# Mid-kernel layer norm between the two graph layers: a smaller first part, early normalising interleaved with the gates, and a new ScalarE/VectorE split of tiles

A Trainium2 kernel in raw Bass, reviewed for correctness before it was run.

## The reference

~~~python
import numpy as np
import jax
import jax.numpy as jnp
def _softmax(x, axis=-1):
    return jax.nn.softmax(x, axis=axis)
def _gelu(x):
    return jax.nn.gelu(x, approximate=True)
def _silu(x):
    return jax.nn.silu(x)
def _sigmoid(x):
    return jax.nn.sigmoid(x)
def _layernorm(x, axis=-1, eps=1e-05):
    m = jnp.mean(x, axis=axis, keepdims=True)
    v = jnp.var(x, axis=axis, keepdims=True)
    return (x - m) / jnp.sqrt(v + eps)
def _scatter_add(tgt, idx, src, axis=0):
    return tgt.at[idx].add(src)
def _segment_sum(src, seg, n):
    return jax.ops.segment_sum(src, seg, n)
kernel_name = 'mk_gnn_preln_d2_gnn_r32_ae26cc'
def setup_inputs(seed: int=0):
    np.random.seed(seed)
    _w = jnp.asarray
    def _rec_inputs():
        import jax
        import jax.numpy as jnp
        _gk = jax.random.key(seed)
        x = -0.000202 + 1 * jax.random.normal(jax.random.fold_in(_gk, 1), (3125, 160), jnp.float32)
        _s = jax.random.randint(jax.random.fold_in(_gk, 2), (50000,), 0, 3125, jnp.int32)
        _d = jax.random.randint(jax.random.fold_in(_gk, 3), (50000,), 0, 3125, jnp.int32)
        _loop = jnp.arange(3125, dtype=jnp.int32)
        src = jnp.concatenate([_s, _d, _loop])
        dst = jnp.concatenate([_d, _s, _loop])
        _o = jnp.argsort(dst, stable=True)
        src = src[_o]
        dst = dst[_o]
        edge_attr_4 = 0.0012443 + 1.0001 * jax.random.normal(jax.random.fold_in(_gk, 12), (103125, 4), jnp.float32)
        edge_attr_64 = 0.000127647 + 1.00004 * jax.random.normal(jax.random.fold_in(_gk, 13), (103125, 64), jnp.float32)
        node_vec1 = jax.random.uniform(jax.random.fold_in(_gk, 15), (3125, 1), jnp.float32, 0.0, 1)
        return (x, src, dst, edge_attr_4, edge_attr_64, node_vec1)
    x, src, dst, edge_attr_4, edge_attr_64, node_vec1 = _rec_inputs()
    def _L0_gnn_setup():
        import jax, jax.numpy as jnp
        import numpy as np
        N, E = (1250, 20000)
        S_IN, V_IN = (64, 32)
        S_MID, V_MID = (96, 128)
        S_OUT, V_OUT = (96, 32)
        R = 64
        FC_HID = 64
        W_NUMEL = 64 + 64 + 32 + 32 + 32
        NUM_NEIGHBORS = 16.0
        def _inv(d):
            return 1.0 / jnp.sqrt(jnp.float32(d))
        def _forward(node_features, node_attr, edge_attr, edge_scalars, lin1_ws, lin1_wv, fc_w1, fc_w2, sc_ws, sc_wv, lin2_ws, lin2_wv, edge_src, edge_dst):
            n = node_features.shape[0]
            s = node_features[:, :S_IN]
            v = node_features[:, S_IN:].reshape(n, V_IN, 3)
            a = node_attr
            sc_s = s @ sc_ws * a * _inv(S_IN)
            sc_v = jnp.einsum('nci,cd->ndi', v, sc_wv) * a[:, :, None] * _inv(V_IN)
            h_s = s @ lin1_ws * a * _inv(S_IN)
            h_v = jnp.einsum('nci,cd->ndi', v, lin1_wv) * a[:, :, None] * _inv(V_IN)
            hid = jax.nn.silu(edge_scalars @ fc_w1 * _inv(R))
            w = hid @ fc_w2 * _inv(FC_HID)
            w1, w2, w3, w4, w5 = jnp.split(w, [64, 128, 160, 192], axis=-1)
            es = h_s[edge_src]
            ev = h_v[edge_src]
            e0 = edge_attr[:, :1]
            e1 = edge_attr[:, 1:4]
            m_s1 = w1 * es * e0
            m_s2 = w4 * jnp.einsum('eci,ei->ec', ev, e1) * _inv(3)
            m_v1 = (w2 * es)[:, :, None] * e1[:, None, :]
            m_v2 = w3[:, :, None] * ev * e0[:, :, None]
            m_v3 = w5[:, :, None] * jnp.cross(ev, e1[:, None, :]) * _inv(2)
            mid_s = jnp.concatenate([m_s1, m_s2], axis=-1)
            mid_v = jnp.concatenate([m_v1, m_v2, m_v3], axis=1)
            inv_nn = 1.0 / jnp.sqrt(jnp.float32(NUM_NEIGHBORS))
            agg_s = jax.ops.segment_sum(mid_s, edge_dst, num_segments=n) * inv_nn
            agg_v = jax.ops.segment_sum(mid_v, edge_dst, num_segments=n) * inv_nn
            o_s = agg_s @ lin2_ws * a * _inv(S_MID)
            o_v = jnp.einsum('nci,cd->ndi', agg_v, lin2_wv) * a[:, :, None] * _inv(V_MID)
            pre_s = sc_s + o_s
            pre_v = sc_v + o_v
            scalars = jax.nn.silu(pre_s[:, :64])
            gates = jax.nn.sigmoid(pre_s[:, 64:96])
            gated = gates[:, :, None] * pre_v
            return jnp.concatenate([scalars, gated.reshape(n, 3 * V_OUT)], axis=-1)
        key = jax.random.key(seed)
        ks = jax.random.split(key, 13)
        return {'node_features': jax.random.normal(ks[0], (N, S_IN + 3 * V_IN), jnp.float32), 'node_attr': jnp.ones((N, 1), jnp.float32), 'edge_src': jax.random.randint(ks[1], (E,), 0, N), 'edge_dst': jax.random.randint(ks[2], (E,), 0, N), 'edge_attr': jax.random.normal(ks[3], (E, 4), jnp.float32), 'edge_scalars': jax.random.normal(ks[4], (E, R), jnp.float32), 'lin1_ws': jax.random.normal(ks[5], (S_IN, S_IN), jnp.float32), 'lin1_wv': jax.random.normal(ks[6], (V_IN, V_IN), jnp.float32), 'fc_w1': jax.random.normal(ks[7], (R, FC_HID), jnp.float32), 'fc_w2': jax.random.normal(ks[8], (FC_HID, W_NUMEL), jnp.float32), 'sc_ws': jax.random.normal(ks[9], (S_IN, S_OUT), jnp.float32), 'sc_wv': jax.random.normal(ks[10], (V_IN, V_OUT), jnp.float32), 'lin2_ws': jax.random.normal(ks[11], (S_MID, S_OUT), jnp.float32), 'lin2_wv': jax.random.normal(ks[12], (V_MID, V_OUT), jnp.float32)}
    _L0_gnn_all = _L0_gnn_setup()
    _L0_gnn_in = {k: v for k, v in _L0_gnn_all.items() if k in ('lin1_ws', 'lin1_wv', 'fc_w1', 'fc_w2', 'sc_ws', 'sc_wv', 'lin2_ws', 'lin2_wv')}
    del _L0_gnn_all
    def _L1_gnn_setup():
        import jax, jax.numpy as jnp
        import numpy as np
        N, E = (50000, 25000)
        MUL0, MUL1 = (64, 32)
        D = MUL0 + 3 * MUL1
        INV3 = float(1.0 / np.sqrt(3.0))
        INV6 = float(1.0 / np.sqrt(6.0))
        C0 = float(1.0 / np.sqrt(MUL0 + MUL1))
        C1 = float(np.sqrt(3.0 / (MUL0 + 2 * MUL1)))
        LIN_S = float(1.0 / np.sqrt(MUL0))
        LIN_V = float(1.0 / np.sqrt(MUL1))
        key = jax.random.key(seed)
        ks = jax.random.split(key, 10)
        x = jax.random.normal(ks[0], (N, D), dtype=jnp.float32)
        sh = jax.random.normal(ks[1], (E, 4), dtype=jnp.float32)
        edge_index = jax.random.randint(ks[2], (2, E), 0, N, dtype=jnp.int64)
        W1 = jax.random.normal(ks[3], (MUL0, MUL0), dtype=jnp.float32)
        W2 = jax.random.normal(ks[4], (MUL1, MUL0), dtype=jnp.float32)
        W3 = jax.random.normal(ks[5], (MUL0, MUL1), dtype=jnp.float32)
        W4 = jax.random.normal(ks[6], (MUL1, MUL1), dtype=jnp.float32)
        W5 = jax.random.normal(ks[7], (MUL1, MUL1), dtype=jnp.float32)
        Ws = jax.random.normal(ks[8], (MUL0, MUL0), dtype=jnp.float32)
        Wv = jax.random.normal(ks[9], (MUL1, MUL1), dtype=jnp.float32)
        return {'x': x, 'sh': sh, 'W1': W1, 'W2': W2, 'W3': W3, 'W4': W4, 'W5': W5, 'Ws': Ws, 'Wv': Wv, 'edge_index': edge_index}
    _L1_gnn_all = _L1_gnn_setup()
    _L1_gnn_in = {k: v for k, v in _L1_gnn_all.items() if k in ('W1', 'W2', 'W3', 'W4', 'W5', 'Ws', 'Wv')}
    del _L1_gnn_all
    return {'x': x, 'src': src, 'dst': dst, 'edge_attr_4': edge_attr_4, 'edge_attr_64': edge_attr_64, 'node_vec1': node_vec1, 'L0_gnn_lin1_ws': _L0_gnn_in['lin1_ws'], 'L0_gnn_lin1_wv': _L0_gnn_in['lin1_wv'], 'L0_gnn_fc_w1': _L0_gnn_in['fc_w1'], 'L0_gnn_fc_w2': _L0_gnn_in['fc_w2'], 'L0_gnn_sc_ws': _L0_gnn_in['sc_ws'], 'L0_gnn_sc_wv': _L0_gnn_in['sc_wv'], 'L0_gnn_lin2_ws': _L0_gnn_in['lin2_ws'], 'L0_gnn_lin2_wv': _L0_gnn_in['lin2_wv'], 'L1_gnn_W1': _L1_gnn_in['W1'], 'L1_gnn_W2': _L1_gnn_in['W2'], 'L1_gnn_W3': _L1_gnn_in['W3'], 'L1_gnn_W4': _L1_gnn_in['W4'], 'L1_gnn_W5': _L1_gnn_in['W5'], 'L1_gnn_Ws': _L1_gnn_in['Ws'], 'L1_gnn_Wv': _L1_gnn_in['Wv']}
def reference(x, src, dst, edge_attr_4, edge_attr_64, node_vec1, L0_gnn_lin1_ws, L0_gnn_lin1_wv, L0_gnn_fc_w1, L0_gnn_fc_w2, L0_gnn_sc_ws, L0_gnn_sc_wv, L0_gnn_lin2_ws, L0_gnn_lin2_wv, L1_gnn_W1, L1_gnn_W2, L1_gnn_W3, L1_gnn_W4, L1_gnn_W5, L1_gnn_Ws, L1_gnn_Wv):
    import jax
    import jax.numpy as jnp
    def _L0_gnn_ref(node_features, node_attr, edge_src, edge_dst, edge_attr, edge_scalars, lin1_ws, lin1_wv, fc_w1, fc_w2, sc_ws, sc_wv, lin2_ws, lin2_wv):
        import jax, jax.numpy as jnp
        import numpy as np
        N, E = (1250, 20000)
        S_IN, V_IN = (64, 32)
        S_MID, V_MID = (96, 128)
        S_OUT, V_OUT = (96, 32)
        R = 64
        FC_HID = 64
        W_NUMEL = 64 + 64 + 32 + 32 + 32
        NUM_NEIGHBORS = 16.0
        def _inv(d):
            return 1.0 / jnp.sqrt(jnp.float32(d))
        def _forward(node_features, node_attr, edge_attr, edge_scalars, lin1_ws, lin1_wv, fc_w1, fc_w2, sc_ws, sc_wv, lin2_ws, lin2_wv, edge_src, edge_dst):
            n = node_features.shape[0]
            s = node_features[:, :S_IN]
            v = node_features[:, S_IN:].reshape(n, V_IN, 3)
            a = node_attr
            sc_s = s @ sc_ws * a * _inv(S_IN)
            sc_v = jnp.einsum('nci,cd->ndi', v, sc_wv) * a[:, :, None] * _inv(V_IN)
            h_s = s @ lin1_ws * a * _inv(S_IN)
            h_v = jnp.einsum('nci,cd->ndi', v, lin1_wv) * a[:, :, None] * _inv(V_IN)
            hid = jax.nn.silu(edge_scalars @ fc_w1 * _inv(R))
            w = hid @ fc_w2 * _inv(FC_HID)
            w1, w2, w3, w4, w5 = jnp.split(w, [64, 128, 160, 192], axis=-1)
            es = h_s[edge_src]
            ev = h_v[edge_src]
            e0 = edge_attr[:, :1]
            e1 = edge_attr[:, 1:4]
            m_s1 = w1 * es * e0
            m_s2 = w4 * jnp.einsum('eci,ei->ec', ev, e1) * _inv(3)
            m_v1 = (w2 * es)[:, :, None] * e1[:, None, :]
            m_v2 = w3[:, :, None] * ev * e0[:, :, None]
            m_v3 = w5[:, :, None] * jnp.cross(ev, e1[:, None, :]) * _inv(2)
            mid_s = jnp.concatenate([m_s1, m_s2], axis=-1)
            mid_v = jnp.concatenate([m_v1, m_v2, m_v3], axis=1)
            inv_nn = 1.0 / jnp.sqrt(jnp.float32(NUM_NEIGHBORS))
            agg_s = jax.ops.segment_sum(mid_s, edge_dst, num_segments=n) * inv_nn
            agg_v = jax.ops.segment_sum(mid_v, edge_dst, num_segments=n) * inv_nn
            o_s = agg_s @ lin2_ws * a * _inv(S_MID)
            o_v = jnp.einsum('nci,cd->ndi', agg_v, lin2_wv) * a[:, :, None] * _inv(V_MID)
            pre_s = sc_s + o_s
            pre_v = sc_v + o_v
            scalars = jax.nn.silu(pre_s[:, :64])
            gates = jax.nn.sigmoid(pre_s[:, 64:96])
            gated = gates[:, :, None] * pre_v
            return jnp.concatenate([scalars, gated.reshape(n, 3 * V_OUT)], axis=-1)
        return _forward(node_features, node_attr, edge_attr, edge_scalars, lin1_ws, lin1_wv, fc_w1, fc_w2, sc_ws, sc_wv, lin2_ws, lin2_wv, edge_src, edge_dst)
    def _L1_gnn_ref(x, sh, W1, W2, W3, W4, W5, Ws, Wv, edge_index):
        import jax, jax.numpy as jnp
        import numpy as np
        N, E = (50000, 25000)
        MUL0, MUL1 = (64, 32)
        D = MUL0 + 3 * MUL1
        INV3 = float(1.0 / np.sqrt(3.0))
        INV6 = float(1.0 / np.sqrt(6.0))
        C0 = float(1.0 / np.sqrt(MUL0 + MUL1))
        C1 = float(np.sqrt(3.0 / (MUL0 + 2 * MUL1)))
        LIN_S = float(1.0 / np.sqrt(MUL0))
        LIN_V = float(1.0 / np.sqrt(MUL1))
        n = x.shape[0]
        src, dst = (edge_index[0], edge_index[1])
        s = x[:, :MUL0]
        v = x[:, MUL0:].reshape(n, MUL1, 3)
        ss, vv = (s[src], v[src])
        e0 = sh[:, 0:1]
        e1 = sh[:, 1:4]
        dot = jnp.einsum('eui,ei->eu', vv, e1)
        out0 = C0 * (ss * e0 @ W1 + dot * INV3 @ W2)
        p3 = (ss @ W3)[:, :, None] * e1[:, None, :] * INV3
        p4 = jnp.einsum('eui,uw->ewi', vv * e0[:, :, None], W4) * INV3
        p5 = jnp.einsum('eui,uw->ewi', jnp.cross(vv, e1[:, None, :]), W5) * INV6
        out1 = C1 * (p3 + p4 + p5)
        m = jnp.concatenate([out0, out1.reshape(-1, 3 * MUL1)], axis=1)
        m_agg = jax.ops.segment_sum(m, dst, num_segments=n)
        hs = m_agg[:, :MUL0] @ Ws * LIN_S
        hv = jnp.einsum('nui,uw->nwi', m_agg[:, MUL0:].reshape(n, MUL1, 3), Wv) * LIN_V
        h = jnp.concatenate([hs, hv.reshape(n, 3 * MUL1)], axis=1)
        return x + jax.nn.relu(h)
    edge_index = jnp.stack([src, dst])
    h = jnp.maximum(_layernorm(x, axis=-1), 0.0)
    x = x + _L0_gnn_ref(h, node_vec1, src, dst, edge_attr_4, edge_attr_64, L0_gnn_lin1_ws, L0_gnn_lin1_wv, L0_gnn_fc_w1, L0_gnn_fc_w2, L0_gnn_sc_ws, L0_gnn_sc_wv, L0_gnn_lin2_ws, L0_gnn_lin2_wv)
    h = jnp.maximum(_layernorm(x, axis=-1), 0.0)
    x = x + _L1_gnn_ref(h, edge_attr_4, L1_gnn_W1, L1_gnn_W2, L1_gnn_W3, L1_gnn_W4, L1_gnn_W5, L1_gnn_Ws, L1_gnn_Wv, edge_index)
    return x
_drawn_inputs = setup_inputs
def setup_inputs(seed=0):
    import zlib
    import numpy as np
    out = dict(_drawn_inputs(seed))
    spreads = {}
    factors = {}
    for name, (base, spread) in spreads.items():
        noise = np.random.default_rng([zlib.crc32(name.encode()), seed]).standard_normal(out[name].shape)
        drawn = base * np.exp(spread * noise) if base else spread * noise
        out[name] = jnp.asarray(drawn.astype(out[name].dtype))
    for name, factor in factors.items():
        out[name] = (out[name] * factor).astype(out[name].dtype)
    return out
~~~

## The kernel before

This version passed the check below.

Parts that the change does not touch are left out, as marked.

~~~python
import numpy as np
from contextlib import ExitStack
import concourse.bass as bass
from concourse import mybir
F32 = mybir.dt.float32
I32 = mybir.dt.int32
ALU = mybir.AluOpType
ACT = mybir.ActivationFunctionType
AXX = mybir.AxisListType.X
RMAX = bass.bass_isa.ReduceOp.max
P = 128
N = 3125
E = 103125
NT = -(-N // P)
NPAD = NT * P
S_CH, V_CH = 64, 32
VC = 3 * V_CH
D = S_CH + VC
W_N = 2 * S_CH + 3 * V_CH
S_OUT = 96
PRE = S_OUT + VC
TILES = 7
CHUNKS = ((0, 4), (4, 7))
GROUP = TILES * P
UNROLL = 4
GROUPS = -(-E // GROUP)
ITERS = GROUPS // UNROLL
assert GROUPS == ITERS * UNROLL
E_PAD = GROUPS * GROUP
REAL = -(-E // P) - (GROUPS - 1) * TILES
SHORT = tuple(tuple(u == UNROLL - 1 and REAL <= a for a, b in CHUNKS) for u in range(UNROLL))
TOP, LOW = (0, 1, 4, 5), (2, 3, 6)
HID = len(TOP) * P
HALVES = 2
PAIR = UNROLL // HALVES
WIN = 32
ACC_W = NPAD + WIN
EPS = 1e-5
BLOCKS = 14
MSG = BLOCKS * WIN
AT_W1, AT_W2, AT_W3, AT_W4, AT_W5 = (12, 13), (2, 4), (9, 10, 11), (5, 8, 1), (0, 3, 6)
PLANE_AT = ((9, 1), (2, 1), (0, 2), (0, 1))
SUM_N = (D, D)
PLANES = tuple(n // WIN for n in SUM_N)
S_ALL, V_ALL = S_OUT + S_CH, 2 * VC
assert S_OUT == VC
ROWS = (S_OUT, D // 2)
PLANES_OF = (((1, 3, 4), tuple(range(PLANES[0]))), (tuple(range(PLANES[1])),) * 2)
BATCH = 5
ROOT_AT = (2, 7, 12, 17)
ROOTS = (0, 18, NT)
BY_ACT = 12
PIECES = ((0, 2), (BY_ACT, 15), (2, 5), (15, 18), (5, 8), (18, 22), (8, BY_ACT), (22, NT))
THIRD = 3
PICKED = ((2,), (0, 2))
MORE_AT = ((), (0,1,2))
PICK_ROWS = ((2,), (0, 1, 2))
PERIOD = 3
LEAD = ITERS % PERIOD
PERIODS = ITERS // PERIOD
assert LEAD == PERIOD - 1
ROW_TILES = (2, 2)
PARTS = (48, 48, 32)
SHARES = ((12,) * 8 + (12, 12, 8, 0),) * 2
AT_ONCE = 12
assert all(sum(n) == P for n in (PARTS, *SHARES))
RAW = TILES + CHUNKS[0][1]
RAW_SLOTS = 4
RAW_SOON = 8
RAW_SETS = ((0, 4), (4, 8), (8, RAW))
HEAD_PIECES = ((0, 5), (5, 10), (10, 15), (15, 20), (20, 23), (23, NT))
LOAD_CHECK = "a transfer with a computed address is checked against the table's end"
def build(nc, x, node_vec, x_node, src_idx, src_rows0, src_rows1, src_by_row, node_id, dst_idx, edge_sh, edge_feat, ident, iota, lin_sc, lin_sc_scale,
          fc1, fc2, big0, big0_scale, l1_pair, l1_pair_scale, l1_out, l1_out_scale, out):
    table = [nc.dram_tensor(f"node_table_{l}", (NPAD, D), F32, kind="Internal").ap() for l in range(2)]
    first_rows = nc.dram_tensor("first_rows", (P, RAW * D), F32, kind="Internal").ap()
    x_v = x.rearrange("(n p) c -> p n c", p=P)
    out_v = out.rearrange("(n p) c -> p n c", p=P)
    table_v = [t.rearrange("(n p) c -> p n c", p=P) for t in table]
    ctx = ExitStack()
    with ctx:
        def sb(name, shape, dt=F32):
            return ctx.enter_context(nc.sbuf_tensor(name, shape, dt))
        def ps(name, shape):
            return ctx.enter_context(nc.psum_tensor(name, shape, F32))
        def sem(name):
            return ctx.enter_context(nc.semaphore(name))
        acc0_all = sb("acc0", [P, 2, ACC_W])
        acc0 = acc0_all[0:ROWS[0], :, :]
        acc1 = sb("acc1", [P, 2, ACC_W])
        acc = (acc0, acc1[0:ROWS[1], :, :])
        hT = acc1[:, :, 0:NPAD]
        X = sb("X", [P, NT, D])
        H = sb("H", [P, NT, D])
        a_col = sb("a_col", [P, NT])
        src = sb("src", [P, GROUPS * TILES], I32)
        dst = sb("dst", [P, GROUPS * TILES], I32)
        rel = sb("rel", [P, GROUPS * TILES])
        sh = sb("sh", [P, GROUPS * TILES, 4])
        feat = sb("feat", [P, HALVES, PAIR * HID])
        first = sb("first", [P, GROUPS])
        least = sb("least", [P, 2, GROUPS])
        both = sb("both", [P, 2, GROUPS])
        span = sb("span", [1, GROUPS])
        place = sb("place", [1, GROUPS])
        place_i = sb("place_i", [1, GROUPS], I32)
        turns_f = sb("turns_f", [1, 1])
        turns_i = sb("turns_i", [1, 3], I32)
        zero = sb("zero", [P, 1])
        pool_sb = sb("pool_sb", [P, 2])
        eps_col = sb("eps_col", [P, 1])
        warm = sb("warm", [P, 1])
        ident_sb = sb("ident_sb", [P, P])
        iota_sb = sb("iota_sb", [P, WIN])
        node_id_sb = sb("node_id_sb", [P, NT])
        by_row = [sb(f"by_row{i}", [1, P], I32) for i in range(2)]
        named = sb("named", [P, max(map(len, PICK_ROWS)), P], I32)
        lin = sb("lin", [P, S_ALL + V_ALL])
        lin_k = sb("lin_k", [P, S_ALL + V_ALL])
        raw_stats = sb("raw_stats", [P, RAW, 6])
        raw_var = sb("raw_var", [P, RAW, 2])
        raw_k = sb("raw_k", [P, RAW])
        wout = sb("wout", [P, 2, D])
        wout_k = sb("wout_k", [P, 2, D])
        pair = sb("pair", [P, 2 * PLANES[1], P])
        pair_k = sb("pair_k", [P, 2 * PLANES[1], P])
        fc1_sb = sb("fc1_sb", [P, P])
        fc2_sb = sb("fc2_sb", [P, W_N])
        big0_sb = sb("big0_sb", [P, PLANES[0], PRE])
        big1_sb = sb("big1_sb", [P, PLANES[1], D])
        stats = sb("stats", [P, NT, 6])
        mean_var = sb("mean_var", [P, NT, 2])
        rstd = sb("rstd", [P, NT])
        shift = sb("shift", [P, NT])
        sig = sb("sig", [P, 4, S_OUT])
        val = sb("val", [P, 4, D])
        g = sb("g", [P, UNROLL * TILES + 2, D])
        sel = sb("sel", [P, 2, TILES, 4 * WIN])
        turned_all = sb("turned", [P, UNROLL, PLANES[0], WIN])
        lin_sb = sb("lin_sb", [S_OUT, 2, UNROLL * WIN])
        work = sb("work", [P, 2 * HID + 2 * TILES * MSG])
        hid = work[:, 0:2 * HID].rearrange("p (b c) -> p b c", b=2)
        prod = work[:, 2 * HID:].rearrange("p (b t c) -> p b t c", b=2, t=TILES)
        by_tile = lambda row: row.rearrange("p (t e) -> p t e", e=P)
        match = ((by_tile(acc1[:, 1, 0:NPAD]),),
                 (by_tile(work[:, 0:NPAD]), by_tile(work[:, NPAD:2 * NPAD]), by_tile(acc0_all[:, 0, 0:NPAD])))
        raw = prod[:, 1, :, :].rearrange("p t c -> p (t c)")[:, 0:RAW * (D + 1)].rearrange("p (t c) -> p t c", c=D + 1)
        rawT = work[:, 0:2 * HID].rearrange("p (s c n) -> p s c n", c=2, n=P)
        blank = prod[:, 0, :, :].rearrange("p t c -> p (t c)")[:, 0:HID]
        big0_k = prod[:, 0, :, :].rearrange("p t c -> p (t c)")[:, 0:PLANES[0] * PRE].rearrange("p (m c) -> p m c", c=PRE)
        w_ps = ps("w_ps", [P, 2, 4, 256])
        banks = w_ps[:].rearrange("p h t c -> p (h t c)").rearrange("p (b c) -> p b c", c=512)
        hid_ps = ps("hid_ps", [P, HID])
        sums = ps("sums", [P, 2, 512])
        mixed = ps("mixed", [P, 512])
        hot = mixed[:, 0:TILES * WIN].rearrange("p (t n) -> p t n", n=WIN)
        steps = mixed[:, TILES * WIN:(TILES + 1) * WIN]
        wanted = mixed[:, 512 - P:512]
        BANKS = 4
        CHUNK_N = [slice(c, min(c + 512, NPAD)) for c in range(0, NPAD, 512)]
        batches = [range(b, b + BATCH) for b in range(0, NT, BATCH)]
        x_in = [sem(f"x_in{b}") for b in range(len(batches))]
        dst_in = sem("dst_in")
        lin_in = sem("lin_in")
        a_in = sem("a_in")
        src_in = sem("src_in")
        src_seen = sem("src_seen")
        src_first = sem("src_first")
        blank_set = sem("blank_set")
        blank_used = sem("blank_used")
        raw_in = [sem(f"raw_in{h}") for h in range(len(RAW_SETS))]
        raw_step = sem("raw_step")
        raw_root = sem("raw_root")
        raw_scaled = sem("raw_scaled")
        raw_ready = sem("raw_ready")
        raw_turned = sem("raw_turned")
        rawT_ready = sem("rawT_ready")
        raw_done = sem("raw_done")
        first_ready = sem("first_ready")
        first_out = sem("first_out")
        first_landed = sem("first_landed")
        first_back = sem("first_back")
        edges_in = sem("edges_in")
        iota_in = sem("iota_in")
        node_id_in = sem("node_id_in")
        named_in = [sem(f"named_in{l}") for l in range(2)]
        by_row_in = [[sem(f"by_row_in{l}{i}") for i in range(2)] for l in range(2)]
        big0_in = sem("big0_in")
        pair_in = sem("pair_in")
        feat_in = [sem(f"feat_in{h}") for h in range(HALVES)]
        zero_set = sem("zero_set")
        steps_set = sem("steps_set")
        lin_ready = sem("lin_ready")
        stats_step = sem("stats_step")
        var_step = sem("var_step")
        root_done = sem("root_done")
        norm_step = sem("norm_step")
        norm_ready = sem("norm_ready")
        h0_ready = sem("h0_ready")
        hT_turned = sem("hT_turned")
        hT_ready = sem("hT_ready")
        lin_done = sem("lin_done")
        rows_ready = sem("rows_ready")
        rows_out = sem("rows_out")
        setup_step = sem("setup_step")
        place_step = sem("place_step")
        least_ready = sem("least_ready")
        both_ready = sem("both_ready")
# ... lines 209 to 222 left out
        var1_step = sem("var1_step")
        root1_done = sem("root1_done")
        norm1_step = sem("norm1_step")
        norm1_ready = sem("norm1_ready")
        h1_ready = sem("h1_ready")
        h1_by_dve = sem("h1_by_dve")
        scaled = sem("scaled")
# ... lines 230 to 236 left out
        y_out = sem("y_out")
        parts = [range(a, b) for a, b in zip(ROOTS, ROOTS[1:])]
        pieces = [range(*ends) for ends in PIECES]
        by_dve = [tiles for tiles in pieces if tiles[0] >= BY_ACT]
        thirds = [range(t, min(t + THIRD, NT)) for t in range(0, NT, THIRD)]
        def load_feat(sp, chunk, h):
# ... lines 243 to 255 left out
        def root(act, tiles, n, var_done, root_done):
            at = slice(tiles[0], tiles[-1] + 1)
            act.wait_ge(var_done, n + 1)
            nc.scalar.activation(rstd[:, at], mean_var[:, at, 1], ACT.Sqrt, bias=eps_col[:, 0:1]).then_inc(root_done, 1)
        def invert(dve, tiles, n, root_done, half_done, ready):
            at = slice(tiles[0], tiles[-1] + 1)
            dve.wait_ge(root_done, n + 1)
            nc.vector.reciprocal(rstd[:, at], rstd[:, at]).then_inc(half_done, 1)
            dve.wait_ge(half_done, n + 1)
            nc.vector.scalar_tensor_tensor(out=shift[:, at], in0=mean_var[:, at, 0], scalar=-1.0, in1=rstd[:, at],
                                           op0=ALU.mult, op1=ALU.mult).then_inc(ready, 1)
        def normalise(t, ready):
            nc.scalar.activation(H[:, t, :], X[:, t, :], ACT.Relu, scale=rstd[:, t:t + 1], bias=shift[:, t:t + 1]).then_inc(ready, 1)
        class Steps:
# ... lines 270 to 321 left out
        def scalar_head(act):
# ... lines 323 to 331 left out
            for t in range(NT):
                b, at = divmod(t, BATCH)
                if at == 0:
                    act.wait_ge(norm_ready, b + 1)
                normalise(t, h0_ready)
                if t in ROOT_AT:
                    n = 1 + ROOT_AT.index(t)
# ... lines 339 to 346 left out
        def vector_head(dve):
# ... lines 348 to 357 left out
            def invert_batch(b):
                invert(dve, batches[b], b, root_done, norm_step, norm_ready)
            nc.vector.memset(eps_col[:], EPS)
            nc.vector.memset(zero[:], 0.0).then_inc(zero_set, 1)
# ... lines 362 to 519 left out
        def edge_layer(layer):
            L = f"l{layer}_"
# ... lines 522 to 887 left out
                                    dve.wait_ge(named_in[layer], 16 * f + 32)
                                    dve.sem_inc(named_read, 1)
                                    dve.sem_inc(match_done, 1)
                                else:
                                    compare(f, p, e, 2, 0, 1, False)
                    if s is None or 1 <= s <= GROUPS:
                        turn(f, o - 1, None if s is None else s - 1)
                    if s == GROUPS:
                        nc.vector.tensor_scalar(rel[:], rel[:], float(WIN), None, ALU.subtract)
                        nc.vector.tensor_scalar(place[:], place[:], float(WIN), float(NPAD), ALU.add, ALU.min)
                    if o >= UNROLL:
                        if o == UNROLL + 1:
                            accumulate(f, it, range(UNROLL), 1)
                    elif o >= 2 and (s is None or UNROLL <= s < GROUPS - 2):
                        accumulate(f, it, range(2 * (o - 2), 2 * (o - 2) + 2), 0)
                with passes(dve) as r:
                    stages(dve, r, stage, GROUPS + 2)
                    pass_over(dve, r)
                    dve.drain()
                    nc.vector.tensor_copy(place_i[:], place[:])
                    dve.drain()
            def tensor(pe):
                def hidden(f, o, s):
                    half, within = divmod(o % UNROLL, PAIR)
                    if within == 0:
                        pe.wait_ge(feat_in[half], 16 * f + 16 * (o // UNROLL + 1))
                    if s != 0:
                        pe.wait_ge(silu_done, UNROLL * f + o)
                    nc.tensor.matmul(hid_ps[:], fc1_sb[:], feat[:, half, within * HID:(within + 1) * HID],
                                     start=True, stop=True).then_inc(hid_done, 1)
                def edge_weights(f, o, h, s):
                    if h == 0:
                        pe.wait_ge(silu_done, UNROLL * f + (o + 1))
                    if s is None or s >= 1:
                        pe.wait_ge(prod_done, 2 * UNROLL * f + (2 * o + h - 1))
                    a, b = CHUNKS[h]
                    for j in range(2):
                        for part, k in ((TOP, 0), (LOW, 1)):
                            if 2 * h + j < len(part) and part[2 * h + j] < tiles_of(s):
                                at = slice(k * S_CH, (k + 1) * S_CH)
                                last = nc.tensor.matmul(w_ps[:, h, part[2 * h + j] - a, 0:W_N],
                                                        hid[at, o % 2, (2 * h + j) * P:(2 * h + j + 1) * P], fc2_sb[at, :],
                                                        tile_position=(k * S_CH, 0), start=True, stop=True)
                    last.then_inc(w_done, 1 if tiles_of(s) == TILES else 2)
                def aggregate(f, it, o, s, p, e):
                    n = tiles_of(s)
                    pe.wait_ge(sel_done, UNROLL * f + (o + 1))
                    if s is None or s >= 2:
                        pe.wait_ge(turn_done, UNROLL * f + (o - 1))
                    if own_weights and o == 0 and fetched(p, s, 2):
                        pe.wait_ge(found_copied, f + 1)
                    if o % UNROLL == 1 and (s is None or s >= UNROLL):
                        pe.wait_ge(lin2_copied, f)
                    for j in range(n):
                        if not own_weights and j in (a for a, b in CHUNKS):
                            wait_gathered(pe, f, it, o, 1 if j else 0)
                        if not own_weights and by_row_at(p, o % UNROLL, j):
                            pe.wait_ge(row_landed[p], 16 * P * e + 16 * P)
                        if not own_weights and j == TILES - 1 and fetched(p, s, o % UNROLL):
                            pe.wait_ge(found_copied, pick_number(f, p, e, picks_of(p).index(o % UNROLL)) + 1)
                        if own_weights and j in (a for a, b in CHUNKS):
                            pe.wait_ge(prod_done, 2 * UNROLL * f + (2 * o + (1 if j else 0) + 1))
                        first_last = dict(start=(j == 0), stop=(j == n - 1))
                        if own_weights:
                            for k in range(4):
                                c, step = PLANE_AT[k]
                                at = slice(k * WIN, (k + 1) * WIN)
                                row = prod[:, o % 2, j, c * WIN:c * WIN + step * width]
                                row = row.rearrange("p (m s n) -> p m s n", s=step, n=WIN)[:, :, 0, :]
                                last = nc.tensor.matmul(sums[at, o % 2, 0:width].rearrange("p (m n) -> p m n", n=WIN),
                                                        sel[:, o % 2, j, at], row,
                                                        tile_position=(0, k * WIN), **first_last)
                        else:
                            last = nc.tensor.matmul(sums[:, o % 2, 0:D], sel[:, o % 2, j, :],
                                                    g[:, slot(p, o % UNROLL, j), :], **first_last)
                    last.then_inc(agg_done, 1)
                def find(f, p, e, i, nxt, first=False):
                    if own_weights and not first:
                        pe.wait_ge(turn_done, UNROLL * f - 1)
                    pe.wait_ge(match_done, pick_number(f, p, e, i, nxt) + 1)
                    for t in range(NT):
                        last = nc.tensor.matmul(found_at[:, i, 0:D], match[layer][i][:, t, :], H[:, t, :],
                                                start=(t == 0), stop=(t == NT - 1))
                    last.then_inc(found, 1)
                def lin2(f, end):
                    pe.wait_ge(turn_done, UNROLL * f + UNROLL * end)
                    for r in range(2):
                        of = PLANES_OF[layer][r]
                        for m in of:
                            last = nc.tensor.matmul(lin_ps[:, r, :].rearrange("p (u n) -> p u n", n=WIN),
                                                    big[:, m, r * rows_of:(r + 1) * rows_of], turned_all[:, :, m, :],
                                                    start=(m == of[0]), stop=(m == of[-1]))
                    last.then_inc(lin2_done, 1)
                def stage(f, it, o, s, p, e, k):
                    before = None if s is None else s - 1
                    if not own_weights:
                        if s == 0:
                            find(f, p, e, 0, 0)
                        if pick_after(o, s, p, 1):
                            find(f, p, e, *pick_after(o, s, p, 1))
                    elif o == 1:
                        if fetched(p, s, 2):
                            find(f, p, e, 0, 0, s == 1)
                        else:
                            pe.sem_inc(found, 1)
                    if own_weights:
                        if s == 0:
                            hidden(f, 0, 0)
                        if s is None or s < GROUPS:
                            edge_weights(f, o, 0, s)
                            if tiles_of(s) == TILES:
                                edge_weights(f, o, 1, s)
                        if s is None or s + 1 < GROUPS:
                            hidden(f, o + 1, None if s is None else s + 1)
                        if s == UNROLL - 1:
                            pe.wait_ge(big0_ready, 1)
                        if s is None or 1 <= s <= GROUPS:
                            aggregate(f, it, o - 1, before, p, e)
                    else:
                        if s is None or s < GROUPS:
                            aggregate(f, it, o, s, p, e)
                    if o % UNROLL == own_weights and (s is None or s >= UNROLL):
                        lin2(f, 1 if o >= UNROLL else 0)
                with passes(pe) as r:
                    stages(pe, r, stage, GROUPS + 2)
                    pass_over(pe, r)
            e = Layer()
            e.sync, e.gpsimd, e.scalar, e.vector, e.tensor = sync, gpsimd, scalar, vector, tensor
            return e
        def tensor_mid(pe):
            for t in range(NT):
                if t >= BANKS:
                    pe.wait_ge(val_ready, t - BANKS + 1)
                for r in range(2):
                    last = nc.tensor.transpose(banks[:, t % BANKS, r * S_OUT:(r + 1) * S_OUT], acc0[:, r, t * P:(t + 1) * P],
                                               ident_sb[0:S_OUT, 0:S_OUT])
                last.then_inc(node0_done, 1)
            pe.wait_ge(val_ready, NT)
            pe.wait_ge(weights_ready, 1)
            for m in range(PLANES[1]):
                if m >= BANKS:
                    pe.wait_ge(comp_copied, m - BANKS + 1)
                for c in range(2):
                    last = nc.tensor.matmul(banks[:, m % BANKS, 0:D], pair[:, 2 * m + c, :], wout[:, c, :],
                                            start=(c == 0), stop=(c == 1))
                last.then_inc(comp_done, 1)
            pe.wait_ge(comp_copied, PLANES[1])
        def scalar_mid(act):
            def gate(t):
                act.wait_ge(node0_done, t + 1)
                if t >= BANKS:
                    act.wait_ge(val_ready, t - BANKS + 1)
                nc.scalar.activation(sig[:, t % BANKS, :], banks[:, t % BANKS, 0:S_OUT], ACT.Sigmoid,
                                     scale=a_col[:, t:t + 1]).then_inc(sig_ready, 1)
            nc.scalar.activation(warm[:], zero[:], ACT.Sigmoid)
            for t in range(NT):
                gate(t)
            root(act, parts[0], 0, var1_step, root1_done)
            act.wait_ge(norm1_ready, 1)
            root(act, parts[1], 1, var1_step, root1_done)
            for u in range(BY_ACT):
                normalise(u, h1_ready)
            nc.scalar.activation(acc[1][:, 0, :], zero[0:ROWS[1], :].to_broadcast([ROWS[1], ACC_W]), ACT.Copy).then_inc(acc1_clear, 1)
            for m in range(PLANES[1]):
                act.wait_ge(comp_done, m + 1)
                nc.scalar.activation(big1_sb[:, m, :], banks[:, m % BANKS, 0:D], ACT.Copy).then_inc(comp_copied, 1)
        def vector_mid(dve):
            n = 0
            for t in range(NT + 2):
                if t < NT:
                    pre = banks[:, t % BANKS, :]
                    dve.wait_ge(node0_done, t + 1)
                    dve.wait_ge(sig_ready, t + 1)
                    if t >= BANKS:
                        dve.wait_ge(x_ready, t - BANKS + 1)
                    nc.vector.scalar_tensor_tensor(out=val[:, t % BANKS, 0:S_CH], in0=pre[:, 0:S_CH],
                                                   scalar=a_col[:, t:t + 1], in1=sig[:, t % BANKS, 0:S_CH],
                                                   op0=ALU.mult, op1=ALU.mult)
                    nc.vector.scalar_tensor_tensor(
                        out=val[:, t % BANKS, S_CH:D].rearrange("p (c i) -> p c i", i=3),
                        in0=pre[:, S_OUT:PRE].rearrange("p (c i) -> p c i", i=3), scalar=a_col[:, t:t + 1],
                        in1=sig[:, t % BANKS, S_CH:S_OUT].unsqueeze(2).to_broadcast([P, V_CH, 3]),
                        op0=ALU.mult, op1=ALU.mult).then_inc(val_ready, 1)
                u = t - 2
                if u >= 0:
                    dve.wait_ge(x_ready, u + 1)
                    last = nc.vector.bn_stats(stats[:, u, :], X[:, u, :])
                    if u == parts[n][-1]:
                        last.then_inc(stats1_step, 1)
                        dve.wait_ge(stats1_step, n + 1)
                        for v in parts[n]:
                            last = nc.vector.bn_aggr(mean_var[:, v, :], stats[:, v, :])
                        last.then_inc(var1_step, 1)
                        n += 1
            n = 0
            for i, own in enumerate(by_dve):
                if n < len(parts) and own[-1] >= parts[n][0]:
                    invert(dve, parts[n], n, root1_done, norm1_step, norm1_ready)
                    n += 1
                    dve.wait_ge(norm1_ready, n)
                for u in own:
                    last = nc.vector.tensor_scalar(H[:, u, :], X[:, u, :], rstd[:, u:u + 1], shift[:, u:u + 1], ALU.mult, ALU.add)
                last.then_inc(scaled, 1)
                dve.wait_ge(scaled, i + 1)
                at = slice(own[0], own[-1] + 1)
                nc.vector.tensor_scalar(H[:, at, :], H[:, at, :], 0.0, None, ALU.max).then_inc(h1_by_dve, 1)
            assert n == len(parts)
            dve.wait_ge(h1_by_dve, len(by_dve))
            nc.vector.tensor_tensor(X[:, BY_ACT:, :], X[:, BY_ACT:, :], H[:, BY_ACT:, :], ALU.add).then_inc(added, 1)
            dve.wait_ge(h1_ready, BY_ACT)
            nc.vector.tensor_tensor(X[:, 0:BY_ACT, :], X[:, 0:BY_ACT, :], H[:, 0:BY_ACT, :], ALU.add).then_inc(added, 1)
            then = Steps(dve, edge_set)
            windows(then)
            dve.wait_ge(pair_in, 64)
            nc.vector.tensor_tensor(pair[:], pair[:], pair_k[:], ALU.mult)
            nc.vector.tensor_tensor(wout[:], wout[:], wout_k[:], ALU.mult).then_inc(weights_ready, 1)
            dve.wait_ge(acc1_clear, 2)
        def gpsimd_mid(pool):
            for t in range(NT):
                pool.wait_ge(val_ready, t + 1)
                nc.gpsimd.tensor_tensor(X[:, t, :], X[:, t, :], val[:, t % BANKS, :], ALU.add).then_inc(x_ready, 1)
        def sync_mid(sp):
            for tiles in pieces:
                at = slice(tiles[0], tiles[-1] + 1)
                if tiles[0] < BY_ACT:
                    sp.wait_ge(h1_ready, tiles[-1] + 1)
                else:
                    sp.wait_ge(h1_by_dve, by_dve.index(tiles) + 1)
                sp.dma_start(table_v[1][:, at, :], H[:, at, :]).then_inc(rows1_out, 16)
        def tensor_tail(pe):
            for b, tiles in enumerate(thirds):
                if b >= BANKS:
                    pe.wait_ge(y_ready, b - BANKS + 1)
                for t in tiles:
                    for r in range(2):
                        c = (t - tiles[0]) * D + r * ROWS[1]
                        last = nc.tensor.transpose(banks[:, b % BANKS, c:c + ROWS[1]], acc[1][:, r, t * P:(t + 1) * P],
                                                   ident_sb[0:ROWS[1], 0:ROWS[1]])
                last.then_inc(node1_done, 1)
        def vector_tail(dve):
            dve.wait_ge(added, 2)
            for b, tiles in enumerate(thirds):
                at = slice(tiles[0], tiles[-1] + 1)
                dve.wait_ge(node1_done, b + 1)
                got = banks[:, b % BANKS, 0:len(tiles) * D].rearrange("p (t c) -> p t c", c=D)
                nc.vector.scalar_tensor_tensor(out=X[:, at, :], in0=got, scalar=0.0, in1=X[:, at, :],
                                               op0=ALU.max, op1=ALU.add).then_inc(y_ready, 1)
        def store(eng, half):
            for b, tiles in enumerate(thirds):
                if b % 2 == half:
                    at = slice(tiles[0], tiles[-1] + 1)
                    eng.wait_ge(y_ready, b + 1)
                    eng.dma_start(out_v[:, at, :], X[:, at, :]).then_inc(y_out, 16)
        first_layer, second_layer = edge_layer(0), edge_layer(1)
        with nc.Block() as block:
            @block.sync
            def _(sp):
                sync_head(sp)
                first_layer.sync(sp)
                sync_mid(sp)
                second_layer.sync(sp)
                store(sp, 0)
                sp.wait_ge(y_out, 16 * len(thirds))
            @block.gpsimd
            def _(pool):
                gpsimd_head(pool)
                pool.wait_ge(src_in, 16)
                pool.sem_inc(src_seen, 1)
                first_layer.gpsimd(pool)
                gpsimd_mid(pool)
                second_layer.gpsimd(pool)
            @block.scalar
            def _(act):
                scalar_head(act)
                scalar_self(act)
                first_layer.scalar(act)
                scalar_mid(act)
                second_layer.scalar(act)
                store(act, 1)
            @block.vector
            def _(dve):
                vector_head(dve)
                vector_raw(dve)
                vector_self(dve)
                first_layer.vector(dve)
                vector_mid(dve)
                second_layer.vector(dve)
                vector_tail(dve)
            @block.tensor
            def _(pe):
                tensor_head(pe)
                tensor_self(pe)
                first_layer.tensor(pe)
                tensor_mid(pe)
                second_layer.tensor(pe)
                tensor_tail(pe)
def _layer0_planes(ws, wv, sign):
    full = np.zeros((4, BLOCKS, WIN, PRE), np.float32)
    def put(k, at, half, to, weights):
        full[k, at[half], :, to] = weights
    scalars = slice(0, S_OUT)
    for h in range(2):
        put(0, AT_W1, h, scalars, ws[h * WIN:(h + 1) * WIN])
    for i in range(3):
        a, b, own = (i + 1) % 3, (i + 2) % 3, slice(S_OUT + i, PRE, 3)
        put(i + 1, AT_W4, i, scalars, ws[S_CH:])
        for h in range(2):
            put(i + 1, AT_W2, h, own, wv[h * WIN:(h + 1) * WIN])
        put(0, AT_W3, i, own, wv[64:96])
        put(b + 1, AT_W5, a, own, wv[96:128])
        put(a + 1, AT_W5, b, own, -wv[96:128] if sign else wv[96:128])
    planes = np.stack([full[k, c:c + PLANES[0] * step:step] for k, (c, step) in enumerate(PLANE_AT)], 1)
    assert np.count_nonzero(planes) == np.count_nonzero(full)
    if not sign:
        for r in range(2):
            for m in set(range(PLANES[0])) - set(PLANES_OF[0][r]):
                assert not planes[m, :, :, r * S_OUT:(r + 1) * S_OUT].any()
    planes = planes.reshape(PLANES[0], P, PRE)
    return np.ascontiguousarray(planes.transpose(1, 0, 2))
def _layer1_pair(w1, w2, w3, w4, w5, sign):
    full = np.zeros((4, D, D), np.float32)
    full[0, 0:S_CH, 0:S_CH] = w1
    for i in range(3):
        a, b = (i + 1) % 3, (i + 2) % 3
        full[i + 1, S_CH + i:D:3, 0:S_CH] = w2
        full[i + 1, 0:S_CH, S_CH + i:D:3] = w3
        full[0, S_CH + i:D:3, S_CH + i:D:3] = w4
        full[b + 1, S_CH + a:D:3, S_CH + i:D:3] = w5
        low = full[a + 1, S_CH + b:D:3, S_CH + i:D:3]
        low[...] = w5
        if sign:
            low *= -1
    planes = np.zeros((PLANES[1], 2, P, 4, WIN), np.float32)
    for k in range(4):
        t = np.zeros((2 * P, D), np.float32)
        t[0:D] = full[k].T
        planes[:, :, :, k, :] = t.reshape(2, P, PLANES[1], WIN).transpose(2, 0, 1, 3)
    return np.ascontiguousarray(planes.reshape(2 * PLANES[1], P, P).transpose(1, 0, 2))
def _node_weights(lin_s, lin_v, sc_s, sc_v):
    to = np.zeros((P, S_ALL + V_ALL), np.float32)
    to[0:S_CH, 0:S_ALL] = np.concatenate([sc_s, lin_s], 1)
    for i in range(3):
        to[P - VC + i:P:3, S_ALL + i * V_CH:S_ALL + (i + 1) * V_CH] = lin_v
        to[P - VC + i:P:3, S_ALL + VC + i:S_ALL + V_ALL:3] = sc_v
    return to
def _block_rows(full):
    c = np.zeros((P, 2, full.shape[1]), np.float32)
    c[:, 0] = full[0:P]
    c[0:D - P, 1] = full[P:D]
    return c
# ... lines 1238 to 1245 left out
def kernel(x, src, dst, edge_attr_4, edge_attr_64, node_vec1, L0_gnn_lin1_ws, L0_gnn_lin1_wv, L0_gnn_fc_w1,
# ... lines 1247 to 1250 left out
    A = lambda v: np.asarray(v)
# ... lines 1252 to 1280 left out
    arrays = {
# ... lines 1282 to 1293 left out
        "iota": np.tile(np.arange(WIN, dtype=np.float32), (P, 1)),
# ... lines 1295 to 1307 left out
    args = [nc.dram_tensor(n + "_dram", v.shape, mybir.dt.from_np(v.dtype), kind="ExternalInput").ap()
            for n, v in arrays.items()]
    out = nc.dram_tensor("out_dram", (NPAD, D), F32, kind="ExternalOutput").ap()
# ... lines 1311 to 1314 left out
~~~

## The change

Between the layers, the second layer norm is to start before every node tile has been gated. The first part of the statistics shrinks to `EARLY = 10` tiles. ScalarE takes its square root after 14 gates and then alternates the remaining gates with `normalise` for those ten tiles, while VectorE inverts the first part inside its gating loop. ScalarE now normalises 17 tiles instead of 12, and `PIECES` is reordered so that table rows are stored in the order in which they become ready.

~~~diff
--- before.py
+++ after.py
@@ -47,11 +47,12 @@
 ROWS = (S_OUT, D // 2)
 PLANES_OF = (((1, 3, 4), tuple(range(PLANES[0]))), (tuple(range(PLANES[1])),) * 2)
 BATCH = 5
 ROOT_AT = (2, 7, 12, 17)
-ROOTS = (0, 18, NT)
-BY_ACT = 12
-PIECES = ((0, 2), (BY_ACT, 15), (2, 5), (15, 18), (5, 8), (18, 22), (8, BY_ACT), (22, NT))
+EARLY = 10
+ROOTS = (0, EARLY, NT)
+BY_ACT = 17
+PIECES = ((0, 5), (5, EARLY), (BY_ACT, 20), (EARLY, 13), (20, 22), (13, 15), (22, NT), (15, BY_ACT))
 THIRD = 3
 PICKED = ((2,), (0, 2))
 MORE_AT = ((), (0,1,2))
 PICK_ROWS = ((2,), (0, 1, 2))
@@ -1039,14 +1040,22 @@
                     act.wait_ge(val_ready, t - BANKS + 1)
                 nc.scalar.activation(sig[:, t % BANKS, :], banks[:, t % BANKS, 0:S_OUT], ACT.Sigmoid,
                                      scale=a_col[:, t:t + 1]).then_inc(sig_ready, 1)
             nc.scalar.activation(warm[:], zero[:], ACT.Sigmoid)
-            for t in range(NT):
+            soon = EARLY + 4
+            for t in range(soon):
                 gate(t)
             root(act, parts[0], 0, var1_step, root1_done)
-            act.wait_ge(norm1_ready, 1)
+            for t in range(soon, NT):
+                gate(t)
+                u = t - soon - 1
+                if u == 0:
+                    act.wait_ge(norm1_ready, 1)
+                if 0 <= u < EARLY:
+                    normalise(u, h1_ready)
             root(act, parts[1], 1, var1_step, root1_done)
-            for u in range(BY_ACT):
+            act.wait_ge(norm1_ready, 2)
+            for u in range(EARLY, BY_ACT):
                 normalise(u, h1_ready)
             nc.scalar.activation(acc[1][:, 0, :], zero[0:ROWS[1], :].to_broadcast([ROWS[1], ACC_W]), ACT.Copy).then_inc(acc1_clear, 1)
             for m in range(PLANES[1]):
                 act.wait_ge(comp_done, m + 1)
@@ -1067,8 +1076,10 @@
                         out=val[:, t % BANKS, S_CH:D].rearrange("p (c i) -> p c i", i=3),
                         in0=pre[:, S_OUT:PRE].rearrange("p (c i) -> p c i", i=3), scalar=a_col[:, t:t + 1],
                         in1=sig[:, t % BANKS, S_CH:S_OUT].unsqueeze(2).to_broadcast([P, V_CH, 3]),
                         op0=ALU.mult, op1=ALU.mult).then_inc(val_ready, 1)
+                if t == EARLY + 6:
+                    invert(dve, parts[0], 0, root1_done, norm1_step, norm1_ready)
                 u = t - 2
                 if u >= 0:
                     dve.wait_ge(x_ready, u + 1)
                     last = nc.vector.bn_stats(stats[:, u, :], X[:, u, :])
@@ -1078,9 +1089,9 @@
                         for v in parts[n]:
                             last = nc.vector.bn_aggr(mean_var[:, v, :], stats[:, v, :])
                         last.then_inc(var1_step, 1)
                         n += 1
-            n = 0
+            n = 1
             for i, own in enumerate(by_dve):
                 if n < len(parts) and own[-1] >= parts[n][0]:
                     invert(dve, parts[n], n, root1_done, norm1_step, norm1_ready)
                     n += 1
~~~

## The check

The check is the build for the chip, then a run in the instruction-level simulator with its race detector on. The run must end, and the outputs must be finite and agree with the reference within bounds. The ways it can end:

A. it passes
B. a data race: two accesses to the same memory (SBUF, PSUM or DRAM) that nothing orders, a PSUM bank conflict among them
C. a semaphore race: a wait that different increments can meet, or an increment or clear that is not ordered with a wait and can change what the wait sees
D. deadlock or hang: instructions wait on each other for ever, whether the build finds the cycle, the simulator stops, or the run times out
E. NaN or inf turns up in an output or on the way
F. wrong values: finite, but they differ from the reference by more than the check allows
G. a read of memory that was never written or still holds another tile's data, or an access out of bounds
H. the build refuses the kernel: no space, an operand or instruction that the hardware rules do not allow, or a check of the builder such as low-precision accumulation
I. the chip stops the program with an error

## The review, before the run

**Constants.** NT = 25, BANKS = 4, EARLY = 10, `soon` = 14. `parts` is 0..9 and 10..24. `by_dve` is (17,20), (20,22), (22,25).

**Least trusted: the early hand-over between ScalarE and VectorE.**

ScalarE runs gates 0..13, then `root(act, parts[0], 0, var1_step, root1_done)`. This needs `var1_step` at 1. VectorE gives that at t = 11, when u = 9 is the last tile of part 0. At t = 11 VectorE needs `sig_ready` 12, and 14 gates have been issued. Gate 13 needs `node0_done` 14 and `val_ready` 10, both of which are reachable. The root therefore runs and `root1_done` becomes 1.

The second ScalarE loop starts at t = 14.
- t = 14: gate(14), u = 14 - 14 - 1 = -1, so nothing more.
- t = 15: gate(15), u = 0, so `act.wait_ge(norm1_ready, 1)`. At this point `sig_ready` has received exactly 16 increments, from gates 0..15.

`norm1_ready` is raised only by the second instruction in `invert`. For part 0 that call is now under `if t == EARLY + 6:`, which is t = 16. It stands after the `if t < NT:` block of the same trip. That block begins with `dve.wait_ge(node0_done, t + 1)` and `dve.wait_ge(sig_ready, t + 1)`, so VectorE needs `sig_ready` at 17 before it can reach the invert.

The 17th increment is gate(16). ScalarE issues it in the trip after the one in which it waits for `norm1_ready`. Each engine runs its waits in program order, so the two wait for each other:
- ScalarE holds at `norm1_ready >= 1` with gate(16) behind it.
- VectorE holds at `sig_ready >= 17` with the invert behind it.

No other engine breaks this cycle. VectorE has finished `val` for 0..15, so `val_ready` is 16. TensorE can transpose tiles up to t = 19 and then waits for `val_ready` 17. GpSimd stops after `x_ready` 16. SP waits for `h1_ready` 5, which is still 0. Inverting at t = 15 would need only `sig_ready` 16, which is available; as written it is one trip late.

The old order had no such cycle. All 25 gates came before the wait, and the invert came after VectorE's whole loop.

**Checked and found safe.**
- Early normalises: t = 15..24 gives u = 0..9, so all ten tiles are covered. Tiles 10..16 follow, so `h1_ready` would total 17 = BY_ACT.
- Second part: `var1_step` 2 comes at t = 26. With `n = 1`, by_dve[0] ends at 19 >= 10, so part 1 is inverted there. `norm1_ready` reaches 2 and `assert n == len(parts)` holds.
- `norm1_step` is waited for at 1 and then 2, matching one increment per invert. The literal 0 in the new call leaves the loop's own `n` alone.
- `PIECES` covers 0..24 once in eight pieces, as before, so `rows1_out` still totals 128. `by_dve.index` follows VectorE's order.
- `rstd` and `shift`: the two parts use disjoint columns. ScalarE's root of 10..24 does not touch what normalise reads for 0..9.
- `X[:, u, :]` for the early tiles: GpSimd's add is ordered by VectorE's `x_ready` wait, then `var1_step`, then `norm1_ready`.
- PSUM banks: TensorE refills bank t % 4 only after `val_ready` t - 3. VectorE reads a bank only after ScalarE's `sig_ready`. The change leaves this alone.
- `sig` reuse: gate(t) waits for `val_ready` t - 3.
- Dtypes and the normalise formula are unchanged. The Sigmoid/Relu interleaving needs no new operand form.

Nothing before the stall looks unordered, so the stall should be the first thing seen.

A 2%, B 1%, C 1%, D 95%, E 0%, F 0%, G 0%, H 1%, I 0%.

Forecast: D.

## The result

The version deadlocked.

~~~text
DeadlockException: Deadlock detected!
simulate(): machine quiescent with 35 timeline(s) still parked — deadlock:
  core 0 I-12338: parked on SemWait { wait: SyncWait { sync_type: semaphore, id: 177, ant_name: Some("norm1_ready"), wait_mode: sem_ge_imm, wait_value: Some(1), wait_reg: None }, receive_overhead_ns: 8 }
  core 0 I-12340: parked on DeviceAcquire { device: Engine { engine: Activation, component: WAIT_STAGE }, role: OTHER, parts: DeviceParts { mask: 65535, mode: 0 } }
  core 0 I-16900: parked on SemWait { wait: SyncWait { sync_type: semaphore, id: 170, ant_name: Some("sig_ready"), wait_mode: sem_ge_imm, wait_value: Some(17), wait_reg: None }, receive_overhead_ns: 11 }
  core 0 I-20781: parked on DeviceAcquire { device: Engine { engine: PE, component: WAIT_STAGE }, role: OTHER, parts: DeviceParts { mask: 65535, mode: 0 } }
  core 0 I-20781: parked on SemWait { wait: SyncWait { sync_type: semaphore, id: 171, ant_name: Some("val_ready"), wait_mode: sem_ge_imm, wait_value: Some(17), wait_reg: None }, receive_overhead_ns: 29 }
  core 0 I-20782: parked on DeviceAcquire { device: Engine { engine: PE, component: WAIT_STAGE }, role: OTHER, parts: DeviceParts { mask: 65535, mode: 0 } }
  core 0 I-20784: parked on DeviceAcquire { device: Engine { engine: PE, component: WAIT_STAGE }, role: OTHER, parts: DeviceParts { mask: 65535, mode: 0 } }
  core 0 I-20785: parked on DeviceAcquire { device: Engine { engine: PE, component: WAIT_STAGE }, role: OTHER, parts: DeviceParts { mask: 65535, mode: 0 } }
  core 0 I-20787: parked on DeviceAcquire { device: Engine { engine: PE, component: WAIT_STAGE }, role: OTHER, parts: DeviceParts { mask: 65535, mode: 0 } }
  core 0 I-20788: parked on DeviceAcquire { device: Engine { engine: PE, component: WAIT_STAGE }, role: OTHER, parts: DeviceParts { mask: 65535, mode: 0 } }
  core 0 I-20790: parked on DeviceAcquire { device: Engine { engine: PE, component: WAIT_STAGE }, role: OTHER, parts: DeviceParts { mask: 65535, mode: 0 } }
  core 0 I-20791: parked on DeviceAcquire { device: Engine { engine: PE, component: WAIT_STAGE }, role: OTHER, parts: DeviceParts { mask: 65535, mode: 0 } }
  core 0 I-2172: parked on SemWait { wait: SyncWait { sync_type: semaphore, id: 178, ant_name: Some("h1_ready"), wait_mode: sem_ge_imm, wait_value: Some(5), wait_reg: None }, receive_overhead_ns: 0 }
  core 0 I-7297: parked on SemWait { wait: SyncWait { sync_type: semaphore, id: 171, ant_name: Some("val_ready"), wait_mode: sem_ge_imm, wait_value: Some(17), wait_reg: None }, receiv
~~~

## The repair

A later version passed the same check. Against the failing version:

~~~diff
--- before.py
+++ after.py
@@ -1071,19 +1071,19 @@
                         dve.wait_ge(x_ready, t - BANKS + 1)
                     nc.vector.scalar_tensor_tensor(out=val[:, t % BANKS, 0:S_CH], in0=pre[:, 0:S_CH],
                                                    scalar=a_col[:, t:t + 1], in1=sig[:, t % BANKS, 0:S_CH],
                                                    op0=ALU.mult, op1=ALU.mult)
                     nc.vector.scalar_tensor_tensor(
                         out=val[:, t % BANKS, S_CH:D].rearrange("p (c i) -> p c i", i=3),
                         in0=pre[:, S_OUT:PRE].rearrange("p (c i) -> p c i", i=3), scalar=a_col[:, t:t + 1],
                         in1=sig[:, t % BANKS, S_CH:S_OUT].unsqueeze(2).to_broadcast([P, V_CH, 3]),
                         op0=ALU.mult, op1=ALU.mult).then_inc(val_ready, 1)
-                if t == EARLY + 6:
+                if t == EARLY + 5:
                     invert(dve, parts[0], 0, root1_done, norm1_step, norm1_ready)
                 u = t - 2
                 if u >= 0:
                     dve.wait_ge(x_ready, u + 1)
                     last = nc.vector.bn_stats(stats[:, u, :], X[:, u, :])
                     if u == parts[n][-1]:
                         last.then_inc(stats1_step, 1)
                         dve.wait_ge(stats1_step, n + 1)
                         for v in parts[n]:
~~~

## Why

**The fault.** ScalarE and VectorE each wait, for the first part of the second layer norm, on something the other will only do later in its own order. Three lines set the distance: `soon = EARLY + 4`, `u = t - soon - 1`, and `if t == EARLY + 6:` before VectorE's new `invert`. With `EARLY = 10`, `soon` is 14 and the invert belongs to trip t = 16.

**ScalarE in code order.**
1. Gates 0..13, then the root of part 0.
2. Trip t = 14: gate(14); u is -1.
3. Trip t = 15: gate(15); u is 0, so `act.wait_ge(norm1_ready, 1)`. This is the waiter.
4. Trip t = 16: gate(16), which would raise `sig_ready` to 17. It stands after the waiter.

**VectorE in code order.**
1. Trips 0..15 complete; they need `sig_ready` up to 16, which gates 0..15 supply.
2. Trip t = 16: `dve.wait_ge(sig_ready, t + 1)`, that is 17. This is the other waiter.
3. The two writes of `val`, the second raising `val_ready` to 17.
4. The `invert` of part 0, whose second instruction, the `scalar_tensor_tensor`, is the only thing that can first raise `norm1_ready`. It stands after that wait.

So ScalarE's wait for `norm1_ready` needs VectorE's invert, which lies behind VectorE's wait for `sig_ready` 17. That wait needs gate(16), which lies behind ScalarE's wait. Neither can move.

**The message.** It shows `norm1_ready` parked at 1 and `sig_ready` parked at 17, the two ends of the cycle. The other semaphore waits printed follow from it:
- `val_ready` at 17 appears twice. TensorE waits for `t - BANKS + 1`, which is 17 at t = 20. GpSimd waits for `t + 1`, which is 17 at t = 16. The second entry's engine is not printed; the code fits GpSimd.
- `h1_ready` at 5 is SP's wait for the first piece, `(0, 5)`.

The `WAIT_STAGE` entries are instructions parked on acquiring an engine's wait stage. The list is cut off, so not all 35 timelines can be read.

**The repair.** One line changes: `t == EARLY + 6` becomes `t == EARLY + 5`. In trip t = 15 VectorE needs `sig_ready` 16, and gate(15) comes before ScalarE's wait. The invert also needs `root1_done` 1. ScalarE's root stands before gate(14) and needs `var1_step` 1, which VectorE gives in trip t = 11. Every step now depends only on earlier ones, so the line removes the cycle itself. It weakens no wait: the invert still waits for its root, and ScalarE still waits for the invert. The later version passed the same check.

**Not involved.** `PIECES`, `BY_ACT = 17`, `n = 1`, the second wait at `norm1_ready` 2 and the normalises of tiles 10..16 are all kept by the repair.

**Other placements, not run.** By the same count the invert could stand in any trip from 12 to 15. In trip 11 it would precede the `var1_step` increment of its own trip and hang in another way. Delaying ScalarE with `u = t - soon - 2` would also break the cycle, but u would then end at 8 and tile 9 would never be normalised there. The evidence does not settle which placement is fastest.

## On a chip

A chip should hang too, because each engine would sit at a semaphore wait whose increment lies behind the other's wait. This rests on the code's order and on the Trainium skill's "Debugging Trainium Hangs", which names unsatisfiable semaphore waits as a cause of kernel hangs. No run on a chip is shown.

## The review in hindsight

The review forecast D and named the cause. The deciding step was counting both loops in one unit: at t = 15 "`sig_ready` has received exactly 16 increments", while the invert's trip needs 17. It placed the invert after the `sig_ready` wait of the same trip and gate(16) after ScalarE's wait, which closes the cycle.

It also followed the other engines to where they stop. The message shows the same values: `val_ready` 17 and `h1_ready` 5. Its remark that "Inverting at t = 15 would need only `sig_ready` 16" is the repair that passed.

Its safe list is consistent with the later version, which keeps all those lines and passes. No real flaw shows.

## What to carry to other kernels

When work is moved into the middle of two engines' loops and they hand results both ways, write down for each wait how many increments the other engine has issued before its own next wait. Here the hand-over was one trip late: 16 gates issued, 17 needed. Count the waits at the top of the trip as conditions of anything placed lower in that trip, and check the early end of the allowed range as well as the late one.
